# A change to a kernel

A Trainium2 kernel in raw Bass. Each change is traced through the code before it is run; then its result is given, and at the end why.

## The inputs

From the reference program:

~~~python
kernel_name = 'mk_conv_preact_d2_conv_nchw64_c01b0d'
~~~

The reference program's inputs, by name, type and shape:

~~~text
x: float32 [4, 64, 256, 256]
L0_conv_w_hidden: float32 [384, 64]
L0_conv_b_hidden: float32 [384]
L0_conv_w_dw: float32 [384, 3, 3]
L0_conv_b_dw: float32 [384]
L0_conv_w_proj: float32 [64, 128]
L0_conv_b_proj: float32 [64]
L0_conv_ln_w: float32 [128]
L0_conv_ln_b: float32 [128]
L1_conv_w_reduce: float32 [64, 64]
L1_conv_b_reduce: float32 [64]
L1_conv_bn_gamma: float32 [64]
L1_conv_bn_beta: float32 [64]
L1_conv_w_span: float32 [9, 64]
L1_conv_b_span: float32 [9]
L1_conv_w_conv2: float32 [64, 64, 3, 3]
L1_conv_b_conv2: float32 [64]
~~~

## The kernel

This version passes the check below. Parts that the changes do not touch are left out, as marked.

~~~python
from contextlib import ExitStack
import numpy as np
import concourse.bass as bass
from concourse import mybir
ALU = mybir.AluOpType
ACT = mybir.ActivationFunctionType
AX_X = mybir.AxisListType.X
F32 = mybir.dt.float32
F16 = mybir.dt.float16
BF16 = mybir.dt.bfloat16
EXP_AND_LN = 6
RMAX = bass.bass_isa.ReduceOp.max
P = 128
C = 64
W = 256
WP = W + 2
PATCH = 8
R = 8
KQ = 4 * C
KV = KQ + P
XTRA = 9
GN_EPS = 1e-5
LN_EPS = 1e-5
BN_EPS = 1e-5
WSCALE = 256.0
GCOL = 64
ORDER = [0, 2, 1, 3]
TAPS = [(dr, dc) for dr in (-1, 0, 1) for dc in (-1, 0, 1)]
def strips_of_layer1(strips):
    return (strips + 1 + 3) // 4 * 4
def build_program(nc, A, NI, S):
    NS = NI * S
    ROWS = NS * R
    NG = NS * 4
    NB = NS // 2
    N1 = strips_of_layer1(NS)
    Y1R = R * (N1 + 2) + 10
    y1 = nc.dram_tensor("y1_scratch", (C, Y1R, W), F32, kind="Internal").ap()
    v_rows = nc.dram_tensor("v_rows_scratch", (11, P), F32, kind="Internal").ap()
    k_stack = nc.dram_tensor("k_stack_scratch", (2, 4, 32, 3, 256), BF16, kind="Internal").ap()
    y1_by_parity = y1.rearrange("c (r two) w -> c two r w", two=2)
    out_by_parity = A["out"].rearrange("c (r two) w -> c two r w", two=2)
    with ExitStack() as ctx:
        def sb(name, shape, dt=F32):
            return ctx.enter_context(nc.sbuf_tensor(name, shape, dt))
        def sem(name):
            return ctx.enter_context(nc.semaphore(name))
        bank_pair = [ctx.enter_context(nc.psum_tensor(f"banks{i}", [P, 2, 512], F32)) for i in range(4)]
        bank = [bank_pair[i // 2][:, i % 2, :] for i in range(8)]
        gn_scale = sb("gn_scale", [P, 2, NI])
        gn_bias = sb("gn_bias", [P, 2, NI])
        pair_avg = sb("pair_avg", [P, P])
# ... lines 53 to 68 left out
        mean_w = sb("mean_w", [P, P])
        ln_wb = sb("ln_wb", [P, 2])
        proj_w = sb("proj_w", [P, C])
        proj_scale = sb("proj_scale", [P, C])
        proj_shift = sb("proj_shift", [P, C])
        b_proj = sb("b_proj", [P, 1])
        y_shift = sb("y_shift", [P, 1])
        tab0 = sb("tab0", [P, NS + 2, 6])
        x_stats = sb("x_stats", [P, NB, 24])
        with ExitStack() as ph:
            def tsb(name, shape, dt=F32):
                return ph.enter_context(nc.sbuf_tensor(name, shape, dt))
            wh = tsb("wh", [P, KV])
            w_dw = tsb("w_dw", [P, 9, KV])
            w_all = tsb("w_all", [P, 9, KV])
            bh = tsb("bh", [P, KV])
            bdw = tsb("bdw", [P, KV])
            bd = tsb("bd", [P, KV])
            btap = tsb("btap", [P, KV])
            b_hi = tsb("b_hi", [P, KV], F16)
            b_sel = tsb("b_sel", [P, 2])
            zrow = tsb("zrow", [C, 18, W])
            wmax = tsb("wmax", [P, 10])
            hid_w = tsb("hid_w", [P, P])
            hid_b = tsb("hid_b", [P, P])
            hid_b_hi = tsb("hid_b_hi", [P, P], F16)
            hid_tmp = tsb("hid_tmp", [P, P])
            row_sel = tsb("row_sel", [P, 4])
            idft_other = tsb("idft_other", [P, P])
            sums = tsb("sums", [P, 2])
            differences = tsb("differences", [P, 2])
            loaded = ph.enter_context(nc.semaphore("weights_loaded"))
            step = ph.enter_context(nc.semaphore("weight_step"))
            maxed = ph.enter_context(nc.semaphore("weight_max"))
            zeroed = ph.enter_context(nc.semaphore("zeros_made"))
            stored = ph.enter_context(nc.semaphore("zeros_stored"))
            turned = ph.enter_context(nc.semaphore("v_rows_turned"))
            v_loaded = ph.enter_context(nc.semaphore("v_rows_loaded"))
            transforms_loaded = ph.enter_context(nc.semaphore("transforms_loaded"))
            v_cleared = ph.enter_context(nc.semaphore("v_rows_cleared"))
            blk = ph.enter_context(nc.Block())
            loads = [(wh[:, 0:KQ], "wh"), (w_dw[:, :, 0:KQ], "w_dw"), (bh[:, 0:KQ], "b_hidden_rows"),
                     (bdw[:, 0:KQ], "w_dw_rows"), (bd[:, 0:KQ], "b_dw_rows"),
                     (b_sel[:], "b_sel"), (ln_wb[:], "ln_wb"), (proj_w[:], "w_projT"),
                     (wh[0:C, KQ:KV], "v_hiddenT"), (wh[C:P, KQ:KV], "v_hiddenT"),
# ... lines 114 to 116 left out
            def _(sp):
                with nc.allow_non_contiguous_dma(reason="eleven short rows, once"):
                    sp.dma_start(v_rows.rearrange("k p -> p k"), A["v_vecs"]).then_inc(turned, 16)
                for dst, name in loads:
                    sp.dma_start(dst, A[name]).then_inc(loaded, 16)
                with nc.allow_non_contiguous_dma(reason="short rows of the transforms, once"):
                    for part in range(2):
                        for half in range(2):
                            for to, of, n in ((0, 2 * half, 2), (2, 4 + 30 * half, 30)):
                                lo, src = C * part + 32 * half + to, C * part + of
                                sp.dma_start(dft[C * half:C * half + C, part, to:to + n],
                                             A["dft"][C * half:C * half + C, src:src + n]).then_inc(transforms_loaded, 16)
                                sp.dma_start(idft[lo:lo + n], A["idft"][src:src + n]).then_inc(transforms_loaded, 16)
                                sp.dma_start(imag_sign[lo:lo + n], A["imag_sign"][src:src + n])\
                                    .then_inc(transforms_loaded, 16)
                    sp.wait_ge(v_cleared, 1)
                    for part in range(2):
                        for half in range(2):
                            lo, src = C * part + 32 * half, C * (1 - part) + 2 * half
                            sp.dma_start(idft_other[lo:lo + 2], A["idft"][src:src + 2]).then_inc(transforms_loaded, 16)
                sp.wait_ge(transforms_loaded, 16 * 28)
                sp.wait_ge(turned, 16)
                sp.dma_start(w_dw[:, :, KQ:KV], v_rows[0:9].partition_broadcast(P)).then_inc(v_loaded, 16)
                sp.wait_ge(v_cleared, 1)
                for part in range(2):
                    p0 = C + 9 * part
                    sp.dma_start(bdw[p0:p0 + 9, KQ:KV], v_rows[0:9]).then_inc(v_loaded, 16)
                    sp.dma_start(bh[p0:p0 + 9, KQ:KV], v_rows[9].partition_broadcast(9)).then_inc(v_loaded, 16)
                    sp.dma_start(bd[p0 + 4:p0 + 5, KQ:KV], v_rows[10:11]).then_inc(v_loaded, 16)
                    for n, tap in enumerate((7, 1)):
                        sp.dma_start(row_sel[p0 + tap:p0 + tap + 1, 2 * n + part:2 * n + part + 1],
                                     A["b_sel"][p0 + tap:p0 + tap + 1, part:part + 1]).then_inc(v_loaded, 16)
                sp.wait_ge(zeroed, 1)
                sp.dma_start(y1[:, 0:R, :], zrow[:, 0:R, :]).then_inc(stored, 16)
                n = 16
                for r0 in range(R + ROWS, Y1R, 18):
                    k = min(18, Y1R - r0)
                    sp.dma_start(y1[:, r0:r0 + k, :], zrow[:, 0:k, :]).then_inc(stored, 16)
                    n += 16
                sp.wait_ge(stored, n)
            @blk.gpsimd
            def _(pool):
                for t in (bh, bdw, bd):
                    nc.gpsimd.memset(t[:, KQ:KV], 0.0)
                nc.gpsimd.memset(row_sel[:], 0.0)
                last = nc.gpsimd.memset(idft_other[:], 0.0)
                last.then_inc(v_cleared, 1)
                nc.gpsimd.memset(zrow[:], 0.0).then_inc(zeroed, 1)
                pool.wait_ge(maxed, 1)
                nc.gpsimd.partition_all_reduce(wmax[:, 6:8], wmax[:, 4:6], P, RMAX).then_inc(maxed, 1)
            @blk.vector
            def _(v):
                count = [0]
                def then(ins):
                    count[0] += 1
                    ins.then_inc(step, 1)
                    v.wait_ge(step, count[0])
                v.wait_ge(loaded, 16 * len(loads))
                v.wait_ge(v_loaded, 16 * 11)
                v.wait_ge(transforms_loaded, 16 * 28)
                then(v.memset(own_sign[:], 1.0))
                for half in range(2):
                    then(v.memset(own_sign[C + 32 * half:C + 32 * half + 2], -1.0))
                    for part in range(2):
                        lo = C * part + 32 * half
                        then(v.memset(imag_sign[lo:lo + 2], 1.0))
                then(v.scalar_tensor_tensor(idft[:], idft[:], own_sign[:, 0:1], idft_other[:], ALU.mult, ALU.add))
# ... lines 184 to 197 left out
                then(v.tensor_copy(hid_b[:], bh[:, KQ:KV]))
                then(v.scalar_tensor_tensor(hid_tmp[:], hid_w[:], -1.0, hid_w[:], ALU.mult, ALU.max))
                then(v.tensor_reduce(wmax[:, 8:9], hid_tmp[:], AX_X, ALU.max))
                then(v.scalar_tensor_tensor(hid_tmp[:], hid_b[:], -1.0, hid_b[:], ALU.mult, ALU.max))
                then(v.tensor_reduce(wmax[:, 9:10], hid_tmp[:], AX_X, ALU.max))
                then(v.tensor_tensor(wmax[:, 5:6], wmax[:, 8:9], wmax[:, 9:10], ALU.max))
                then(v.scalar_tensor_tensor(bh[:], btap[:], -1.0, btap[:], ALU.mult, ALU.max))
                then(v.tensor_reduce(wmax[:, 3:4], bh[:], AX_X, ALU.max))
                v.tensor_tensor(wmax[:, 4:5], wmax[:, 0:1], wmax[:, 3:4], ALU.max).then_inc(maxed, 1)
                v.wait_ge(maxed, 2)
                then(v.tensor_scalar(wmax[:, 7:8], wmax[:, 7:8], 1e-30, 1.0 / WSCALE, ALU.max, ALU.mult))
                then(v.reciprocal(wmax[:, 8:9], wmax[:, 7:8]))
                then(v.tensor_scalar(tap_w[:, 0:9], tap_w[:, 0:9], wmax[:, 7:8], None, ALU.mult))
                then(v.tensor_scalar(hid_w[:], hid_w[:], wmax[:, 8:9], None, ALU.mult))
                then(v.tensor_copy(hid_hi[:], hid_w[:]))
                then(v.memset(hid_lo_top[:], 0.0))
                then(v.tensor_tensor(hid_lo[0:C], hid_w[0:C], hid_hi[0:C], ALU.subtract))
                then(v.tensor_copy(hid_lo_top[0:C], hid_lo[0:C]))
                then(v.tensor_scalar(hid_b[:], hid_b[:], wmax[:, 8:9], None, ALU.mult))
# ... lines 217 to 231 left out
                then(v.tensor_copy(w_lo_pair[C:P], w_dw[C:P, 3:6, :]))
                then(v.tensor_copy(w_lo_one[0:C], w_dw[0:C, 6:8, :]))
                then(v.tensor_copy(w_lo_one[C:P, 0, :], w_dw[C:P, 8, :]))
                then(v.tensor_scalar(btap[:], btap[:], wmax[:, 0:1], None, ALU.mult))
                then(v.tensor_copy(b_hi[:], btap[:]))
                then(v.tensor_tensor(btap[:], btap[:], b_hi[:], ALU.subtract))
                then(v.tensor_scalar(btap[:], btap[:], b_sel[:, 1:2], None, ALU.mult))
                then(v.scalar_tensor_tensor(btap[:], b_hi[:], b_sel[:, 0:1], btap[:], ALU.mult, ALU.add))
                then(v.tensor_copy(w_lo_one[C:P, 1, :], btap[C:P]))
        def group_norm_params(blk_sems, v, layer, mv, tmp, i0, i1, averages):
            step, asked, answered, count = blk_sems
            images = slice(i0, i1)
            def then(ins):
                count[0] += 1
                ins.then_inc(step, 1)
                v.wait_ge(step, count[0])
            mean, var = mv[:, :, 0], mv[:, :, 1]
            then(v.tensor_tensor(tmp[:, 0, :], mean, mean, ALU.mult))
            then(v.tensor_tensor(tmp[:, 1, :], tmp[:, 0, :], var, ALU.add))
            then(v.tensor_copy(tmp[:, 0, :], mean))
            v.tensor_copy(tmp[:, 2, :], mean).then_inc(asked, 1)
            v.wait_ge(answered, 1)
            then(v.tensor_copy(tmp[:, 0:2, :], averages[:, 0:2 * (i1 - i0)].rearrange("p (a i) -> p a i", a=2)))
            then(v.tensor_tensor(tmp[:, 2, :], tmp[:, 0, :], tmp[:, 0, :], ALU.mult))
            then(v.tensor_tensor(tmp[:, 2, :], tmp[:, 1, :], tmp[:, 2, :], ALU.subtract))
            v.tensor_scalar(tmp[:, 2, :], tmp[:, 2, :], 0.0, GN_EPS, ALU.max, ALU.add).then_inc(asked, 1)
            v.wait_ge(answered, 2)
            then(v.reciprocal(gn_scale[:, layer, images], tmp[:, 2, :]))
            then(v.scalar_tensor_tensor(gn_bias[:, layer, images], tmp[:, 0, :], -1.0, gn_scale[:, layer, images],
                                        ALU.mult, ALU.mult))
            return then
        def group_norm_root(act, asked, answered, tmp):
            act.wait_ge(asked, 2)
            act.activation(tmp[:, 2, :], tmp[:, 2, :], ACT.Sqrt).then_inc(answered, 1)
        IT = NB // NI
        LEAD = 2 if NI > 1 else 0
        with ExitStack() as ph:
            CH = 2 * R
            NC = (IT + LEAD) // 2
            NST = CH * W // 512
            xc = ph.enter_context(nc.sbuf_tensor("xc", [P, 2, CH * W], F32))
            mv = ph.enter_context(nc.sbuf_tensor("mv", [P, 1, 2], F32))
            tmp = ph.enter_context(nc.sbuf_tensor("tmp", [P, 3, 1], F32))
            loaded = [ph.enter_context(nc.semaphore(f"chunk_loaded{i}")) for i in range(2)]
            used = ph.enter_context(nc.semaphore("chunk_used"))
            step = ph.enter_context(nc.semaphore("gn0_step"))
            asked = ph.enter_context(nc.semaphore("gn0_asked"))
            answered = ph.enter_context(nc.semaphore("gn0_answered"))
            blk = ph.enter_context(nc.Block())
            @blk.sync
            def _(sp):
                for i in range(NC):
                    if i >= 2:
                        sp.wait_ge(used, i - 1)
                    for h in range(2):
                        row = 1 + 2 * CH * i + CH * h
                        sp.dma_start(xc[C * h:C * h + C, i % 2, :].rearrange("p (r w) -> p r w", w=W),
                                     A["x"][:, row:row + CH, :]).then_inc(loaded[i % 2], 16)
            @blk.vector
            def _(v):
                for i in range(NC):
                    v.wait_ge(loaded[i % 2], 32 * (i // 2 + 1))
                    for n in range(NST):
                        last = v.bn_stats(x_stats[:, 2 * i + n // 4, 6 * (n % 4):6 * (n % 4) + 6],
                                          xc[:, i % 2, 512 * n:512 * n + 512])
                    last.then_inc(used, 1)
                v.wait_ge(used, NC)
                v.bn_aggr(mv[:, 0, :], x_stats[:, 0:IT, :].rearrange("p a k -> p (a k)")).then_inc(step, 1)
                v.wait_ge(step, 1)
                then = group_norm_params((step, asked, answered, [1]), v, 0, mv, tmp, 0, 1, bank[0])
                for col, src in ((0, gn_scale), (1, gn_bias)):
                    then(v.tensor_copy(tab0[:, 0:S, col:col + 1], src[:, 0:1, 0:1].to_broadcast([P, S, 1])))
            @blk.scalar
            def _(act):
                group_norm_root(act, asked, answered, tmp)
            @blk.tensor
            def _(pe):
                pe.wait_ge(asked, 1)
                for q in range(4):
                    for a in range(2):
                        made = pe.matmul(bank[0][32 * q:32 * q + 32, a:a + 1], pair_avg[:, 32 * q:32 * q + 32], tmp[:, a, :],
                                         start=True, stop=True)
                made.then_inc(answered, 1)
        y_stats = sb("y_stats", [P, NS * 2, 6])
        with ExitStack() as ph:
            def tsb(name, shape, dt=F32):
                return ph.enter_context(nc.sbuf_tensor(name, shape, dt))
            def tsem(name):
                return ph.enter_context(nc.semaphore(name))
            SL = R + 3
            SLP = R + 4
            xr = [tsb(f"xr{b}", [P, SL, W]) for b in range(2)]
            x_res = [tsb(f"x_res{b}", [P, R, 2 * GCOL]) for b in range(2)]
            xn = tsb("xn", [P, W, SLP])
            hi_all = tsb("hi_all", [P, WP, SLP], F16)
            hl_all = tsb("hl_all", [P, WP, SLP], F16)
# ... lines 328 to 345 left out
            eps = tsb("eps", [P, 1])
            xs = tsb("xs", [P, R * W])
            mv = tsb("mv0", [P, 1, 2])
            tmp = tsb("tmp0", [P, 3, 1])
            g_root = tsb("root0", [P, 4])
            ys = [tsb(f"ys{b}", [P, R, 2 * GCOL]) for b in range(2)]
            x_loaded = [tsem(f"x_loaded{b}") for b in range(2)]
            res_loaded = [tsem(f"res_loaded{b}") for b in range(2)]
            ind_loaded = tsem("ind_loaded")
            buffers_zeroed = tsem("buffers_zeroed")
            par_ready = tsem("par_ready")
            xn_made = tsem("xn_made")
            xn_masked = tsem("xn_masked")
            hi_made = tsem("hi_made")
            below_copied = tsem("below_copied")
            low_made = tsem("low_made")
            stacks_ready = tsem("stacks_ready")
            qk_conv = tsem("qk_conv")
            qk_copied = tsem("qk_copied")
# ... lines 365 to 402 left out
            def run(eng, body, tail=None):
                body(0, True, NI > 1, None, False)
                start = 1
                for n in range(1, NI + 1):
                    end = n * IT - 2 if n < NI else NB - 1
                    for i0, i1 in ((start, start + 1), (start + 1, end)):
                        if i0 < i1:
                            with eng.Fori(i0, i1) as i:
                                body(i, False, n < NI, None, False)
                    if n < NI:
                        with eng.Fori(end, end + 1) as i:
                            body(i, False, n < NI - 1, n, False)
                    start = n * IT - 1
                with eng.Fori(NB - 1, NB) as i:
                    body(i, False, False, None, True)
                if tail:
                    tail()
            @blk.sync
            def _(sp):
                def load(row, b):
                    sp.dma_start(xr[b][0:C, 1:SL, :], A["x"][:, bass.ds(row, R + 2), :]).then_inc(x_loaded[b], 16)
                    sp.dma_start(xr[b][C:P, 0:SL - 1, :], A["x"][:, bass.ds(row, R + 2), :]).then_inc(x_loaded[b], 16)
                def load_res(row, b):
                    for h in range(2):
                        sp.dma_start(x_res[b][C * h:C * h + C],
                                     A["x"][:, bass.ds(row, R), 2 * GCOL * h:2 * GCOL * h + 2 * GCOL]).then_inc(res_loaded[b], 16)
                def store(row, b):
                    for h in range(2):
                        sp.dma_start(y1[:, bass.ds(row, R), 2 * GCOL * h:2 * GCOL * h + 2 * GCOL],
                                     ys[b][C * h:C * h + C]).then_inc(y_stored[b], 16)
                def load_stats(row):
                    for h in range(2):
                        sp.dma_start(xs[C * h:C * h + C].rearrange("p (r w) -> p r w", w=W),
                                     A["x"][:, bass.ds(row + R * h, R), :]).then_inc(xs_loaded, 16)
                def body(i, first, stats, image, last):
                    if stats:
                        row = (i + (IT + LEAD)) * (2 * R) + 1
                        if first:
                            load_stats(row)
                        else:
                            row, read = sp.snap(row), sp.snap(i + 0)
                            sp.wait_ge(xs_read, read)
                            load_stats(row)
                    for b in range(2):
                        if not (last and b == 1):
                            of, halves_before = i * 2 * R + (b + 2) * R, i * 4 + 2 * b + 2
                            if not first:
                                of, halves_before = sp.snap(of), sp.snap(halves_before)
                            sp.wait_ge(xn_made, halves_before)
                            load(of, b)
                        if not (first and b == 0):
                            to, of_res, pairs_before = i * 2 * R + b * R, i * 2 * R + (b + 1) * R + 1, i * 4 + 2 * b
                            if not first:
                                to, of_res, pairs_before = sp.snap(to), sp.snap(of_res), sp.snap(pairs_before)
                            sp.wait_ge(pair_ready, pairs_before)
                            load_res(of_res, 1 - b)
                            store(to, 1 - b)
                sp.dma_start(ind[:], A["ind"]).then_inc(ind_loaded, 16)
                sp.wait_ge(buffers_zeroed, 1)
                for b in range(2):
                    load(R * b, b)
                    load_res(R * b + 1, b)
                run(sp, body)
                sp.wait_ge(pair_ready, 2 * NS)
                store(NS * R, 1)
                sp.wait_ge(y_stored[0], 16 * NS)
                sp.wait_ge(y_stored[1], 16 * NS)
                sp.wait_ge(x_loaded[0], 32 * (NS // 2) + 32)
                sp.wait_ge(res_loaded[0], 32 * (NS // 2) + 32)
            @blk.gpsimd
            def _(pool):
                nc.gpsimd.memset(eps[:], LN_EPS)
                for t in xr + [xn, hi_all, hl_all] + hi_ind + hi_side:
                    last = nc.gpsimd.memset(t[:], 0.0)
                last.then_inc(buffers_zeroed, 1)
                def low_parts(s, half):
                    pool.wait_ge(hi_made, s + 1)
                    if not isinstance(s, int) or s >= 1:
                        pool.wait_ge(stacks_ready, s + 0)
                    c0, c1 = W // 2 * half, W // 2 * half + W // 2
                    nc.gpsimd.tensor_tensor(hl_all[C:P, 1 + c0:1 + c1, 1:SL], xn[C:P, c0:c1, 0:SL - 1],
                                            hi_all[C:P, 1 + c0:1 + c1, 0:SL - 1], ALU.subtract).then_inc(low_made, 1)
                    pool.wait_ge(low_made, s * 2 + (half + 1))
                def imaginary(i, k, any_before):
                    pool.wait_ge(q_im_ready, i * 8 + k)
                    if any_before:
                        pool.wait_ge(u_step, i * 8 + (k - 1))
                    nc.gpsimd.tensor_tensor(u_im[:], q_im[:], k_swap[:], ALU.mult).then_inc(u_made, 1)
                    pool.wait_ge(u_made, i * 8 + k)
                    pool.wait_ge(k_read, i * 8 + k)
                    nc.gpsimd.tensor_tensor(u[:], u[:], u_im[:], ALU.add).then_inc(u_step, 1)
                def less_mean(i, k):
                    pool.wait_ge(means_ready, i * 8 + k)
                    u4 = u[:].rearrange("p (t c) -> p t c", t=4)
                    nc.gpsimd.tensor_tensor(u4, u4, u_mean[:].unsqueeze(2).to_broadcast([P, 4, P]), ALU.subtract)\
                        .then_inc(u_ready, 1)
                def body(i, first, stats, image, last):
                    for k in range(8):
                        if k % 4 == 2:
                            pool.wait_ge(u_ready, i * 8 + (k - 1))
                            low_parts(i * 2 + (k // 4 + 1), 0)
                        if not (first and k == 0):
                            imaginary(i, k, not (first and k == 1))
                            less_mean(i, k)
                        if k % 4 == 2:
                            pool.wait_ge(u_ready, i * 8 + k)
                            low_parts(i * 2 + (k // 4 + 1), 1)
                def tail():
                    imaginary(NB, 0, True)
                    less_mean(NB, 0)
                pool.wait_ge(xn_masked, 1)
                for half in range(2):
                    low_parts(0, half)
                run(pool, body, tail)
            @blk.tensor
            def _(pe):
                def conv(b, out, tile, before_last):
                    n = 0
                    def one(src, dc, w):
                        nonlocal n
                        px = src[:, 16 * tile + dc + 1:16 * tile + dc + 17, :].rearrange("p c r -> p (c r)")
# ... lines 524 to 534 left out
                def conv_v(b, cg, before_last):
                    n = 0
                    def one(src, dc, w):
                        nonlocal n
                        px = src[:, GCOL * cg + dc + 1:GCOL * cg + dc + 1 + GCOL, :].rearrange("p c r -> p (c r)")
# ... lines 540 to 592 left out
                def variance(i, k, any_before):
# ... lines 594 to 598 left out
                    last.then_inc(var_done, 1)
                def averages(image):
                    pe.wait_ge(gn_asked, 2 * image - 1)
                    for a in range(2):
# ... lines 603 to 742 left out
            def _(v):
# ... lines 744 to 792 left out
                def taps(i, k, n0, n1):
                    v_out = by_column(v_s[k % 4][:])
                    for n in range(n0, n1):
# ... lines 796 to 801 left out
                        v.scalar_tensor_tensor(v_out, hidden_v[:, 1 + dc:GCOL + 1 + dc, 1 + dr:R + 1 + dr], tap_w[:, t:t + 1],
                                               v_out, ALU.mult, ALU.add).then_inc(v_tapped, 1)
                def means(i, k):
                    v.wait_ge(u_step, i * 8 + k)
                    v.tensor_reduce(u_mean[:], u[:].rearrange("p (t c) -> p t c", t=4), AX_X, ALU.add).then_inc(u_summed, 1)
                    v.wait_ge(u_summed, i * 8 + k)
                    v.tensor_scalar(u_mean[:], u_mean[:], 1.0 / P, None, ALU.mult).then_inc(means_ready, 1)
                def finish(i, k):
# ... lines 810 to 821 left out
                    v.scalar_tensor_tensor(out, b_var[:].rearrange("p (c r) -> p r c", r=R), b_proj[:, 0:1],
                                           x_res[sb_][:, :, GCOL * m:GCOL * m + GCOL], ALU.add, ALU.add).then_inc(fin_read, 1)
                    v.wait_ge(fin_read, done)
                    v.tensor_tensor(out, out, t_n[:].rearrange("p (c r) -> p r c", r=R), ALU.add).then_inc(fin_step, 1)
                    v.wait_ge(fin_step, done)
                    v.bn_stats(y_stats[:, bass.ds(i * 4 + ((k - 2) // 2 - 1), 1), :].rearrange("p a k -> p (a k)"),
                               out).then_inc(pair_ready, 1)
                def x_chunk(i):
# ... lines 830 to 833 left out
                    last.then_inc(xs_read, 1)
                def then(ins):
                    gn_steps[0] += 1
                    ins.then_inc(gn_step, 1)
                    v.wait_ge(gn_step, gn_steps[0])
                def next_means(image):
                    mean, var = mv[:, :, 0], mv[:, :, 1]
                    v.wait_ge(xs_read, (image + 1) * IT - (IT + LEAD))
                    then(v.bn_aggr(mv[:, 0, :], x_stats[:, image * IT:image * IT + IT, :].rearrange("p a k -> p (a k)")))
                    then(v.tensor_tensor(tmp[:, 0, :], mean, mean, ALU.mult))
                    then(v.tensor_tensor(tmp[:, 1, :], tmp[:, 0, :], var, ALU.add))
                    v.tensor_copy(tmp[:, 0, :], mean).then_inc(gn_asked, 1)
                def next_variance(image):
                    v.wait_ge(gn_answered, 3 * image - 2)
                    v.tensor_copy(tmp[:, 0:2, :], b_v[:, 0:2].rearrange("p (a i) -> p a i", i=1)).then_inc(gn_step, 1)
                    gn_steps[0] += 1
                    v.wait_ge(gn_step, gn_steps[0])
                    then(v.tensor_tensor(tmp[:, 2, :], tmp[:, 0, :], tmp[:, 0, :], ALU.mult))
                    then(v.tensor_tensor(tmp[:, 2, :], tmp[:, 1, :], tmp[:, 2, :], ALU.subtract))
                    v.tensor_scalar(tmp[:, 2, :], tmp[:, 2, :], 0.0, GN_EPS, ALU.max, ALU.add).then_inc(gn_asked, 1)
                def next_params(image):
                    v.wait_ge(gn_answered, 3 * image)
# ... lines 856 to 894 left out
                        if k % 4 == 0:
                            masks(s, b)
                def tail():
                    product(NB, 0, True)
                    times_v(NB, 0, True)
                    means(NB, 0)
                    finish(NB, 0)
                    times_v(NB, 1, True)
                    finish(NB, 2)
                v.wait_ge(buffers_zeroed, 1)
                v.wait_ge(ind_loaded, 16)
                params(0, 0)
                params(1, 1)
                masks(0, 0)
                high_stacks(0, 0)
                high_below(0, 0)
                both_stacks(0, 0)
                run(v, body, tail)
        tab1 = sb("tab1", [P, N1 + 2, 10])
        wr = sb("wr", [P, P])
        with ExitStack() as ph:
            def tsb(name, shape, dt=F32):
                return ph.enter_context(nc.sbuf_tensor(name, shape, dt))
            def tsem(name):
                return ph.enter_context(nc.semaphore(name))
# ... lines 920 to 938 left out
            NQ = NS // 4
            @blk.sync
            def _(sp):
                for dst, name in ((wr[:], "w_reduceT"), (half_avg[:], "half_avg"), (vecs[:], "bn_vecs"),
                                  (tab1[:], "tab1")):
                    sp.dma_start(dst, A[name]).then_inc(w_loaded, 16)
                def load(i, b, first):
                    rows = [(i * 4 + b) * R + (R + 4 * h) for h in range(2)]
                    if not first:
                        rows = [sp.snap(row) for row in rows]
                        sp.wait_ge(r_made, i * 8 + 2 * (b - 3))
                    for h, row in enumerate(rows):
                        sp.dma_start(yc[b][C * h:C * h + C], y1[:, bass.ds(row, 4), :]).then_inc(y_loaded[b], 16)
                for b in range(4):
                    load(0, b, True)
                if NQ > 1:
                    with sp.Fori(1, NQ) as i:
                        for b in range(4):
                            load(i, b, False)
            @blk.scalar
            def _(act):
                group_norm_root(act, asked, answered, tmp)
                act.wait_ge(asked, 4)
                act.activation(acc[:, 7:8], acc[:, 7:8], ACT.Sqrt).then_inc(answered, 1)
            @blk.tensor
            def _(pe):
                pe.wait_ge(asked, 1)
                pe.matmul(bank[0][:, 0:2 * NI], pair_avg[:], tmp[:, 0:2, :].rearrange("p a i -> p (a i)"),
                          start=True, stop=True).then_inc(answered, 1)
                pe.wait_ge(scaled, 1)
                pe.matmul(bank[1][:, 0:NI], wr[:], gn_bias[:, 1, :], start=True, stop=True).then_inc(answered, 1)
                def products(img, j, b, first):
                    i = img * (NQ // NI) + j
                    pe.wait_ge(y_loaded[b], i * 32 + 32)
                    for h in range(2):
                        bk = 2 + 2 * (b % 2) + h
                        if not (first and b < 2):
                            pe.wait_ge(r_read, i * 8 + (2 * b + h - 3))
                        last = pe.matmul(bank[bk][:], wrs[:, img, :], yc[b][:, 2 * h:2 * h + 2, :].rearrange("p r w -> p (r w)"),
                                         start=True, stop=True)
                        last.then_inc(r_made, 1)
                for img in range(NI):
                    if img == 0:
                        for b in range(4):
                            products(0, 0, b, True)
                    j0 = 1 if img == 0 else 0
                    if NQ // NI > j0:
                        with pe.Fori(j0, NQ // NI) as j:
                            for b in range(4):
                                products(img, j, b, False)
                pe.wait_ge(asked, 3)
                pe.matmul(bank[1][:, 0:2], half_avg[:], acc[:, 0:2], start=True, stop=True).then_inc(answered, 1)
            @blk.vector
            def _(v):
                PERI = 2 * NS // NI
                for i in range(NI):
                    last = v.bn_aggr(mv[:, i, :], y_stats[:, PERI * i:PERI * i + PERI, :].rearrange("p a k -> p (a k)"))
                last.then_inc(step, 1)
                v.wait_ge(step, 1)
                v.tensor_scalar(mv[:, :, 0], mv[:, :, 0], y_shift[:, 0:1], None, ALU.subtract).then_inc(step, 1)
                v.wait_ge(step, 2)
                count = [2]
                then = group_norm_params((step, asked, answered, count), v, 1, mv, tmp, 0, NI, bank[0])
                then(v.tensor_scalar(const[:], gn_scale[:, 1, :], y_shift[:, 0:1], None, ALU.mult))
                then(v.tensor_tensor(gn_bias[:, 1, :], gn_bias[:, 1, :], const[:], ALU.subtract))
                v.wait_ge(w_loaded, 64)
                for i in range(NI):
                    last = v.tensor_scalar(wrs[:, i, :], wr[:], gn_scale[:, 1, i:i + 1], None, ALU.mult)
                last.then_inc(scaled, 1)
                with v.Fori(0, NQ) as i:
                    for b in range(4):
                        for h in range(2):
                            v.wait_ge(r_made, i * 8 + (2 * b + h + 1))
                            v.bn_stats(rst[:, bass.ds(i * 4 + b, 1), 6 * h:6 * h + 6].rearrange("p a k -> p (a k)"),
                                       bank[2 + 2 * (b % 2) + h][:]).then_inc(r_read, 1)
                v.wait_ge(r_read, 2 * NS)
                for i in range(NI):
                    last = v.bn_aggr(rmv[:, i, :], rst[:, S * i:S * i + S, :].rearrange("p a k -> p (a k)"))
                then(last)
                v.wait_ge(answered, 3)
                then(v.tensor_copy(const[:], bank[1][:, 0:NI]))
                then(v.tensor_tensor(rmv[:, :, 0], rmv[:, :, 0], const[:], ALU.add))
                then(v.tensor_scalar(rmv[:, :, 0], rmv[:, :, 0], vecs[:, 0:1], None, ALU.add))
                then(v.tensor_tensor(const[:], rmv[:, :, 0], rmv[:, :, 0], ALU.mult))
                then(v.tensor_tensor(rmv[:, :, 1], rmv[:, :, 1], const[:], ALU.add))
                then(v.tensor_reduce(acc[:, 0:2], rmv[:].rearrange("p i k -> p k i"), AX_X, ALU.add))
                v.tensor_copy(acc[:, 2:4], acc[:, 0:2]).then_inc(asked, 1)
                v.wait_ge(answered, 4)
                then(v.tensor_scalar(acc[:, 4:6], bank[1][:, 0:2], 1.0 / NI, None, ALU.mult))
                then(v.tensor_tensor(acc[:, 6:7], acc[:, 4:5], acc[:, 4:5], ALU.mult))
                then(v.tensor_tensor(acc[:, 7:8], acc[:, 5:6], acc[:, 6:7], ALU.subtract))
                v.tensor_scalar(acc[:, 7:8], acc[:, 7:8], 0.0, BN_EPS, ALU.max, ALU.add).then_inc(asked, 1)
                v.wait_ge(answered, 5)
                then(v.reciprocal(acc[:, 7:8], acc[:, 7:8]))
                then(v.tensor_tensor(bn_alpha[:], acc[:, 7:8], vecs[:, 1:2], ALU.mult))
                then(v.tensor_tensor(acc[:, 6:7], vecs[:, 0:1], acc[:, 4:5], ALU.subtract))
                then(v.scalar_tensor_tensor(bn_shift[:], acc[:, 6:7], bn_alpha[:, 0:1], vecs[:, 2:3], ALU.mult, ALU.add))
                for kind, src in ((0, gn_scale), (4, gn_bias)):
                    for i in range(NI):
                        lo = S * i + 1
                        then(v.tensor_copy(tab1[:, lo:lo + S, kind:kind + 4],
                                           src[:, 1:2, i:i + 1].to_broadcast([P, S, 4])))
                    nxt = tab1[C:P, 0:S * (NI - 1) + 1:S, :] if NI > 1 else tab1[C:P, 0:1, :]
                    for col in (1, 3):
                        then(v.tensor_copy(nxt[:, :, kind + col], src[C:P, 1, :]))
                    then(v.memset(tab1[C:P, S:NS + 1:S, kind + 2:kind + 3], 0.0))
                    then(v.memset(tab1[0:C, S:NS + 1:S, kind + 3:kind + 4], 0.0))
        with ExitStack() as ph:
            def tsb(name, shape, dt=F32):
                return ph.enter_context(nc.sbuf_tensor(name, shape, dt))
            def tsem(name):
                return ph.enter_context(nc.semaphore(name))
# ... lines 1051 to 1128 left out
                def store(r, b):
                    for h in range(2):
                        sp.dma_start(out_by_parity[:, h, bass.ds(r, 4), :], by_row(res[b][C * h:C * h + C]))\
                            .then_inc(out_stored[b], 16)
# ... lines 1133 to 1185 left out
            def _(pool):
                for t in x_mid + x_up + x_down + z:
                    last = nc.gpsimd.memset(t[:], 0.0)
                last.then_inc(zeroed, 1)
                for t in kern_parts + [sel_f, span_b]:
                    last = nc.gpsimd.memset(t[:], 0.0)
                last.then_inc(zeroed, 1)
                def body(i, first):
                    for k in range(4):
                        if not (first and k < 3):
                            b = (k - 3) % 2
                            pool.wait_ge(resid_added[0], i * 4 + (k - 2))
                            pool.wait_ge(resid_added[1], i * 4 + (k - 2))
                            pool.wait_ge(log2_ready, i * 4 + (k - 2))
                            nc.gpsimd.tensor_tensor(res[b][:], res[b][:], ab2[b][:], ALU.add).then_inc(out_ready, 1)
                        for n in range(6):
                            pool.wait_ge(prod_ready, i * 36 + (9 * k + n + 2))
                            if n == 0 and not (first and k == 0):
                                pool.wait_ge(x_step, i * 8 + 2 * k)
                            if n:
                                pool.wait_ge(pool_step, i * 24 + (6 * k + n))
                            nc.gpsimd.tensor_tensor(part_sum[:], prod[0][:] if n == 0 else part_sum[:], prod[n + 1][:], ALU.add)\
                                .then_inc(pool_step, 1)
                run1(pool, body)
# ... lines 1210 to 1288 left out
                def params(u, b):
                    act.copy(par[b][:], tab1[:, bass.ds(u, 1), :].rearrange("p a k -> p (a k)")).then_inc(par_ready, 1)
# ... lines 1291 to 1478 left out
    row, patch, col = m % 8, m // 64, m // 8 % 8
# ... lines 1480 to 1498 left out
    tab0 = np.ones((P, NS + 2, 6))
# ... lines 1500 to 1535 left out
def kernel(**inputs):
# ... lines 1537 to 1540 left out
    NI, _, H, _ = x.shape
    S = H // R
# ... lines 1543 to 1553 left out
    rows = np.zeros((P, KQ), x.dtype)
# ... lines 1555 to 1588 left out
    A, feeds = {}, {}
    for name, a in arrays.items():
        feeds[f"in_{name}_dram"] = a
        A[name] = nc.dram_tensor(f"in_{name}_dram", a.shape, mybir.dt.from_np(a.dtype), kind="ExternalInput").ap()
    A["out"] = nc.dram_tensor("out_0_dram", (C, R * N1, W), F32, kind="ExternalOutput").ap()
# ... lines 1594 to 1598 left out
~~~

## The check

Each version is built for the chip and then run in the instruction-level simulator with its race detector on. The run must end, and the outputs must be finite and agree with the reference within bounds. A version can fail by a data race, a semaphore race, a deadlock, NaN or inf, wrong values, a read of memory that it has not written, or a refusal by the build. The simulator fills memory that was never written with NaN and refuses most reads of bytes that still belong to an earlier tile. The race detector takes semaphore waits and drains, with what follows from them, as order. Queue order serves between TensorE's matmuls and transposes, except in the row-tile case below; on another engine it does not order a compute instruction's write after an earlier compute instruction's read, whatever the distance. It also counts as data races, when nothing orders them, two engines on one PSUM bank and 32-partition quadrant, reads included; two matmuls from different row tiles of one tiling mode into one bank and quadrant; and two Pool instructions in which different Q7 cores both read or both write the same 16 partitions, the cores being counted from each operand's start partition. A wait on an engine's compute instruction covers its earlier compute instructions. Most reads of SBUF or PSUM bytes last written under another tensor's name are refused, padding included.

## Change 1, to the kernel above

~~~diff
--- before.py
+++ after.py
@@ -75,6 +75,33 @@
         y_shift = sb("y_shift", [P, 1])
         tab0 = sb("tab0", [P, NS + 2, 6])
         x_stats = sb("x_stats", [P, NB, 24])
+        def group_norm_params(blk_sems, v, layer, mv, tmp, i0, i1, averages):
+            step, asked, answered, count = blk_sems
+            images = slice(i0, i1)
+            def then(ins):
+                count[0] += 1
+                ins.then_inc(step, 1)
+                v.wait_ge(step, count[0])
+            mean, var = mv[:, :, 0], mv[:, :, 1]
+            then(v.tensor_tensor(tmp[:, 0, :], mean, mean, ALU.mult))
+            then(v.tensor_tensor(tmp[:, 1, :], tmp[:, 0, :], var, ALU.add))
+            then(v.tensor_copy(tmp[:, 0, :], mean))
+            v.tensor_copy(tmp[:, 2, :], mean).then_inc(asked, 1)
+            v.wait_ge(answered, 1)
+            then(v.tensor_copy(tmp[:, 0:2, :], averages[:, 0:2 * (i1 - i0)].rearrange("p (a i) -> p a i", a=2)))
+            then(v.tensor_tensor(tmp[:, 2, :], tmp[:, 0, :], tmp[:, 0, :], ALU.mult))
+            then(v.tensor_tensor(tmp[:, 2, :], tmp[:, 1, :], tmp[:, 2, :], ALU.subtract))
+            v.tensor_scalar(tmp[:, 2, :], tmp[:, 2, :], 0.0, GN_EPS, ALU.max, ALU.add).then_inc(asked, 1)
+            v.wait_ge(answered, 2)
+            then(v.reciprocal(gn_scale[:, layer, images], tmp[:, 2, :]))
+            then(v.scalar_tensor_tensor(gn_bias[:, layer, images], tmp[:, 0, :], -1.0, gn_scale[:, layer, images],
+                                        ALU.mult, ALU.mult))
+            return then
+        def group_norm_root(act, asked, answered, tmp):
+            act.wait_ge(asked, 2)
+            act.activation(tmp[:, 2, :], tmp[:, 2, :], ACT.Sqrt).then_inc(answered, 1)
+        IT = NB // NI
+        LEAD = 2 if NI > 1 else 0
         with ExitStack() as ph:
             def tsb(name, shape, dt=F32):
                 return ph.enter_context(nc.sbuf_tensor(name, shape, dt))
@@ -87,7 +114,6 @@
             btap = tsb("btap", [P, KV])
             b_hi = tsb("b_hi", [P, KV], F16)
             b_sel = tsb("b_sel", [P, 2])
-            zrow = tsb("zrow", [C, 18, W])
             wmax = tsb("wmax", [P, 10])
             hid_w = tsb("hid_w", [P, P])
             hid_b = tsb("hid_b", [P, P])
@@ -100,8 +126,18 @@
             loaded = ph.enter_context(nc.semaphore("weights_loaded"))
             step = ph.enter_context(nc.semaphore("weight_step"))
             maxed = ph.enter_context(nc.semaphore("weight_max"))
-            zeroed = ph.enter_context(nc.semaphore("zeros_made"))
-            stored = ph.enter_context(nc.semaphore("zeros_stored"))
+            CH = 2 * R
+            NC = (IT + LEAD) // 2
+            NST = CH * W // 512
+            NXC = 4
+            xc = tsb("xc", [P, NXC, CH * W])
+            mv = tsb("mv", [P, 1, 2])
+            tmp = tsb("tmp", [P, 3, 1])
+            chunk_loaded = [ph.enter_context(nc.semaphore(f"chunk_loaded{i}")) for i in range(NXC)]
+            chunk_used = ph.enter_context(nc.semaphore("chunk_used"))
+            gn_step = ph.enter_context(nc.semaphore("gn0_step"))
+            asked = ph.enter_context(nc.semaphore("gn0_asked"))
+            answered = ph.enter_context(nc.semaphore("gn0_answered"))
             turned = ph.enter_context(nc.semaphore("v_rows_turned"))
             v_loaded = ph.enter_context(nc.semaphore("v_rows_loaded"))
             transforms_loaded = ph.enter_context(nc.semaphore("transforms_loaded"))
@@ -146,14 +182,6 @@
                     for n, tap in enumerate((7, 1)):
                         sp.dma_start(row_sel[p0 + tap:p0 + tap + 1, 2 * n + part:2 * n + part + 1],
                                      A["b_sel"][p0 + tap:p0 + tap + 1, part:part + 1]).then_inc(v_loaded, 16)
-                sp.wait_ge(zeroed, 1)
-                sp.dma_start(y1[:, 0:R, :], zrow[:, 0:R, :]).then_inc(stored, 16)
-                n = 16
-                for r0 in range(R + ROWS, Y1R, 18):
-                    k = min(18, Y1R - r0)
-                    sp.dma_start(y1[:, r0:r0 + k, :], zrow[:, 0:k, :]).then_inc(stored, 16)
-                    n += 16
-                sp.wait_ge(stored, n)
             @blk.gpsimd
             def _(pool):
                 for t in (bh, bdw, bd):
@@ -161,16 +189,41 @@
                 nc.gpsimd.memset(row_sel[:], 0.0)
                 last = nc.gpsimd.memset(idft_other[:], 0.0)
                 last.then_inc(v_cleared, 1)
-                nc.gpsimd.memset(zrow[:], 0.0).then_inc(zeroed, 1)
                 pool.wait_ge(maxed, 1)
                 nc.gpsimd.partition_all_reduce(wmax[:, 6:8], wmax[:, 4:6], P, RMAX).then_inc(maxed, 1)
+            @blk.scalar
+            def _(act):
+                for i in range(NC):
+                    if i >= NXC:
+                        act.wait_ge(chunk_used, i - NXC + 1)
+                    for h in range(2):
+                        row = 1 + 2 * CH * i + CH * h
+                        act.dma_start(xc[C * h:C * h + C, i % NXC, :].rearrange("p (r w) -> p r w", w=W),
+                                      A["x"][:, row:row + CH, :]).then_inc(chunk_loaded[i % NXC], 16)
+                group_norm_root(act, asked, answered, tmp)
+            @blk.tensor
+            def _(pe):
+                pe.wait_ge(asked, 1)
+                for q in range(4):
+                    for a in range(2):
+                        made = pe.matmul(bank[0][32 * q:32 * q + 32, a:a + 1], pair_avg[:, 32 * q:32 * q + 32], tmp[:, a, :],
+                                         start=True, stop=True)
+                made.then_inc(answered, 1)
             @blk.vector
             def _(v):
                 count = [0]
+                def chunks(i0, i1):
+                    for i in range(i0, min(i1, NC)):
+                        v.wait_ge(chunk_loaded[i % NXC], 32 * (i // NXC + 1))
+                        for n in range(NST):
+                            last = v.bn_stats(x_stats[:, 2 * i + n // 4, 6 * (n % 4):6 * (n % 4) + 6],
+                                              xc[:, i % NXC, 512 * n:512 * n + 512])
+                        last.then_inc(chunk_used, 1)
                 def then(ins):
                     count[0] += 1
                     ins.then_inc(step, 1)
                     v.wait_ge(step, count[0])
+                chunks(0, 2)
                 v.wait_ge(loaded, 16 * len(loads))
                 v.wait_ge(v_loaded, 16 * 11)
                 v.wait_ge(transforms_loaded, 16 * 28)
@@ -204,6 +257,7 @@
                 then(v.scalar_tensor_tensor(bh[:], btap[:], -1.0, btap[:], ALU.mult, ALU.max))
                 then(v.tensor_reduce(wmax[:, 3:4], bh[:], AX_X, ALU.max))
                 v.tensor_tensor(wmax[:, 4:5], wmax[:, 0:1], wmax[:, 3:4], ALU.max).then_inc(maxed, 1)
+                chunks(2, 4)
                 v.wait_ge(maxed, 2)
                 then(v.tensor_scalar(wmax[:, 7:8], wmax[:, 7:8], 1e-30, 1.0 / WSCALE, ALU.max, ALU.mult))
                 then(v.reciprocal(wmax[:, 8:9], wmax[:, 7:8]))
@@ -238,80 +292,13 @@
                 then(v.tensor_scalar(btap[:], btap[:], b_sel[:, 1:2], None, ALU.mult))
                 then(v.scalar_tensor_tensor(btap[:], b_hi[:], b_sel[:, 0:1], btap[:], ALU.mult, ALU.add))
                 then(v.tensor_copy(w_lo_one[C:P, 1, :], btap[C:P]))
-        def group_norm_params(blk_sems, v, layer, mv, tmp, i0, i1, averages):
-            step, asked, answered, count = blk_sems
-            images = slice(i0, i1)
-            def then(ins):
-                count[0] += 1
-                ins.then_inc(step, 1)
-                v.wait_ge(step, count[0])
-            mean, var = mv[:, :, 0], mv[:, :, 1]
-            then(v.tensor_tensor(tmp[:, 0, :], mean, mean, ALU.mult))
-            then(v.tensor_tensor(tmp[:, 1, :], tmp[:, 0, :], var, ALU.add))
-            then(v.tensor_copy(tmp[:, 0, :], mean))
-            v.tensor_copy(tmp[:, 2, :], mean).then_inc(asked, 1)
-            v.wait_ge(answered, 1)
-            then(v.tensor_copy(tmp[:, 0:2, :], averages[:, 0:2 * (i1 - i0)].rearrange("p (a i) -> p a i", a=2)))
-            then(v.tensor_tensor(tmp[:, 2, :], tmp[:, 0, :], tmp[:, 0, :], ALU.mult))
-            then(v.tensor_tensor(tmp[:, 2, :], tmp[:, 1, :], tmp[:, 2, :], ALU.subtract))
-            v.tensor_scalar(tmp[:, 2, :], tmp[:, 2, :], 0.0, GN_EPS, ALU.max, ALU.add).then_inc(asked, 1)
-            v.wait_ge(answered, 2)
-            then(v.reciprocal(gn_scale[:, layer, images], tmp[:, 2, :]))
-            then(v.scalar_tensor_tensor(gn_bias[:, layer, images], tmp[:, 0, :], -1.0, gn_scale[:, layer, images],
-                                        ALU.mult, ALU.mult))
-            return then
-        def group_norm_root(act, asked, answered, tmp):
-            act.wait_ge(asked, 2)
-            act.activation(tmp[:, 2, :], tmp[:, 2, :], ACT.Sqrt).then_inc(answered, 1)
-        IT = NB // NI
-        LEAD = 2 if NI > 1 else 0
-        with ExitStack() as ph:
-            CH = 2 * R
-            NC = (IT + LEAD) // 2
-            NST = CH * W // 512
-            xc = ph.enter_context(nc.sbuf_tensor("xc", [P, 2, CH * W], F32))
-            mv = ph.enter_context(nc.sbuf_tensor("mv", [P, 1, 2], F32))
-            tmp = ph.enter_context(nc.sbuf_tensor("tmp", [P, 3, 1], F32))
-            loaded = [ph.enter_context(nc.semaphore(f"chunk_loaded{i}")) for i in range(2)]
-            used = ph.enter_context(nc.semaphore("chunk_used"))
-            step = ph.enter_context(nc.semaphore("gn0_step"))
-            asked = ph.enter_context(nc.semaphore("gn0_asked"))
-            answered = ph.enter_context(nc.semaphore("gn0_answered"))
-            blk = ph.enter_context(nc.Block())
-            @blk.sync
-            def _(sp):
-                for i in range(NC):
-                    if i >= 2:
-                        sp.wait_ge(used, i - 1)
-                    for h in range(2):
-                        row = 1 + 2 * CH * i + CH * h
-                        sp.dma_start(xc[C * h:C * h + C, i % 2, :].rearrange("p (r w) -> p r w", w=W),
-                                     A["x"][:, row:row + CH, :]).then_inc(loaded[i % 2], 16)
-            @blk.vector
-            def _(v):
-                for i in range(NC):
-                    v.wait_ge(loaded[i % 2], 32 * (i // 2 + 1))
-                    for n in range(NST):
-                        last = v.bn_stats(x_stats[:, 2 * i + n // 4, 6 * (n % 4):6 * (n % 4) + 6],
-                                          xc[:, i % 2, 512 * n:512 * n + 512])
-                    last.then_inc(used, 1)
-                v.wait_ge(used, NC)
-                v.bn_aggr(mv[:, 0, :], x_stats[:, 0:IT, :].rearrange("p a k -> p (a k)")).then_inc(step, 1)
-                v.wait_ge(step, 1)
-                then = group_norm_params((step, asked, answered, [1]), v, 0, mv, tmp, 0, 1, bank[0])
+                chunks(4, NC)
+                v.wait_ge(chunk_used, NC)
+                v.bn_aggr(mv[:, 0, :], x_stats[:, 0:IT, :].rearrange("p a k -> p (a k)")).then_inc(gn_step, 1)
+                v.wait_ge(gn_step, 1)
+                then_gn = group_norm_params((gn_step, asked, answered, [1]), v, 0, mv, tmp, 0, 1, bank[0])
                 for col, src in ((0, gn_scale), (1, gn_bias)):
-                    then(v.tensor_copy(tab0[:, 0:S, col:col + 1], src[:, 0:1, 0:1].to_broadcast([P, S, 1])))
-            @blk.scalar
-            def _(act):
-                group_norm_root(act, asked, answered, tmp)
-            @blk.tensor
-            def _(pe):
-                pe.wait_ge(asked, 1)
-                for q in range(4):
-                    for a in range(2):
-                        made = pe.matmul(bank[0][32 * q:32 * q + 32, a:a + 1], pair_avg[:, 32 * q:32 * q + 32], tmp[:, a, :],
-                                         start=True, stop=True)
-                made.then_inc(answered, 1)
+                    then_gn(v.tensor_copy(tab0[:, 0:S, col:col + 1], src[:, 0:1, 0:1].to_broadcast([P, S, 1])))
         y_stats = sb("y_stats", [P, NS * 2, 6])
         with ExitStack() as ph:
             def tsb(name, shape, dt=F32):
@@ -352,6 +339,7 @@
             x_loaded = [tsem(f"x_loaded{b}") for b in range(2)]
             res_loaded = [tsem(f"res_loaded{b}") for b in range(2)]
             ind_loaded = tsem("ind_loaded")
+            edges_stored = tsem("edges_stored")
             buffers_zeroed = tsem("buffers_zeroed")
             par_ready = tsem("par_ready")
             xn_made = tsem("xn_made")
@@ -462,7 +450,14 @@
                 for b in range(2):
                     load(R * b, b)
                     load_res(R * b + 1, b)
+                n = 0
+                for r0, r1 in ((0, R), (R + ROWS, Y1R)):
+                    for row in range(r0, r1, XTRA):
+                        rows = min(XTRA, r1 - row)
+                        sp.dma_start(y1[:, row:row + rows, :], A["x"][:, 1 + ROWS:1 + ROWS + rows, :]).then_inc(edges_stored, 16)
+                        n += 16
                 run(sp, body)
+                sp.wait_ge(edges_stored, n)
                 sp.wait_ge(pair_ready, 2 * NS)
                 store(NS * R, 1)
                 sp.wait_ge(y_stored[0], 16 * NS)
@@ -471,10 +466,6 @@
                 sp.wait_ge(res_loaded[0], 32 * (NS // 2) + 32)
             @blk.gpsimd
             def _(pool):
-                nc.gpsimd.memset(eps[:], LN_EPS)
-                for t in xr + [xn, hi_all, hl_all] + hi_ind + hi_side:
-                    last = nc.gpsimd.memset(t[:], 0.0)
-                last.then_inc(buffers_zeroed, 1)
                 def low_parts(s, half):
                     pool.wait_ge(hi_made, s + 1)
                     if not isinstance(s, int) or s >= 1:
@@ -901,6 +892,17 @@
                     finish(NB, 0)
                     times_v(NB, 1, True)
                     finish(NB, 2)
+                v.memset(eps[:], LN_EPS)
+                for b in range(2):
+                    v.memset(xr[b][0:C, 0, :], 0.0)
+                    v.memset(xr[b][C:P, SL - 1, :], 0.0)
+                    v.memset(hi_side[b][C:P, W:WP, :], 0.0)
+                    for col in (0, WP - 1):
+                        v.memset(hi_ind[b][C:P, col, :], 0.0)
+                for t in (hi_all, hl_all):
+                    for col in (0, WP - 1):
+                        v.memset(t[:, col, :], 0.0)
+                v.memset(xn[:, :, SL:SLP], 0.0).then_inc(buffers_zeroed, 1)
                 v.wait_ge(buffers_zeroed, 1)
                 v.wait_ge(ind_loaded, 16)
                 params(0, 0)
~~~

### Trace

1. The hunks, in order.
 - `group_norm_params`, `group_norm_root`, `IT` and `LEAD` move ahead of the weights phase, unchanged.
 - `zrow`, `zeroed` and `stored` go. `xc` with `NXC = 4` slots, `mv`, `tmp`, four `chunk_loaded`, `chunk_used`, `gn_step`, `asked` and `answered` join the weights scope.
 - Sync loses the zero stores into `y1`; Pool loses the `zrow` memset.
 - Scalar issues the chunk loads and then runs the root; Tensor runs the pair averages into `bank[0]`; Vector interleaves `chunks(...)`.
 - The separate statistics block disappears and its work ends the weights block.
 - In the attention phase `edges_stored` is new, and `y1` edges are copied from rows of `A["x"]`.
 - Pool's whole-tensor memsets become Vector memsets of strips of `eps`, `xr`, `hi_side`, `hi_ind`, `hi_all`, `hl_all` and `xn`.

2. Names and scopes. Vector's weight steps use `step` with its own `count`, while the statistics use `gn_step` with `[1]`. The `bn_aggr` increments `gn_step` to 1, so the next `then` inside `group_norm_params` expects 2. The new name `then_gn` does not replace the local `then`. `loaded` remains the weights semaphore and the chunks use `chunk_loaded`. No counter is shared.

3. Chunk ring. Take S = 32 and more than one image as an example: IT = 16, LEAD = 2, NC = 9. Chunks 0 to 3 load at once. Chunk 4 waits `chunk_used >= 1`, chunk 5 waits 2, and chunk 8 waits 5. Slot 0 holds chunks 0, 4 and 8, and Vector waits 32, 64 and 96 on `chunk_loaded[0]`. Could chunk 4's increments meet the wait for chunk 0? Chunk 4 is issued only after `chunk_used` is 1, which follows Vector's wait at 32. Each load overwrites a slot whose last `bn_stats` has incremented `chunk_used`, and a wait on that instruction covers the seven before it. The ring is ordered.

4. Can the ring deadlock against the weights? `chunks(0, 2)` needs only Scalar's loads. Sync waits for `turned`, `v_cleared` and transfers it issued itself, none of which depends on Vector. `chunks(2, 4)` stands between the increment of `maxed` to 1 and the wait for 2; Pool can answer during that time. `chunks(4, NC)` frees slots in order: Scalar's wait for chunk 8 is met after chunk 4. No cycle appears.

5. Statistics. Chunk i writes `x_stats` rows 2i and 2i + 1; NST is 16·256/512 = 8, so n // 4 is 0 or 1. Chunk 8 reaches row 17 = IT + LEAD − 1. Vector waits `chunk_used >= NC` before `bn_aggr` reads rows 0 to IT − 1. The same-engine read after write that the Trainium skill's VectorE page warns about is closed by that wait.

6. Is `pair_avg` in place for Tensor now that no block boundary stands between? Part of the `loads` list is left out. If it is among those loads, the chain closes: Vector waits `loaded` for the full list, then increments `asked`, and Tensor waits `asked >= 1`. The printed lines show no other loader. `answered` gets 1 from Tensor; Scalar waits `asked >= 2`, which Vector sends only after `answered >= 1`. So `answered` values 1 and 2 have one source each. Vector reads `bank[0]` after Tensor's last matmul and no other printed instruction in the block uses a bank.

7. Space in the weights phase. `xc` takes 4·4096·4 = 65,536 bytes a partition; `zrow` gave back 18,432. `w_dw` and `w_all` are 13,824 each, and the other printed temporaries about 11 KiB. The phase comes to about 103 KiB above the persistent tensors, part of whose list is left out. The printed persistent tensors are small, against about 208 KiB usable, so a refusal is not indicated, but the total cannot be formed.

8. `y1` edges. Strip stores start at `to` = R for strip 0 and end at NS·R + R = R + ROWS. The edge copies cover [0, R) and [R + ROWS, Y1R), which do not meet them. For NS a multiple of four N1 = NS + 4, so the second range is 50 rows: five copies of 9 and one of 5, plus one for the first range. n is 112, and `sp.wait_ge(edges_stored, n)` follows the run. The readers are in later blocks.

9. Are the source rows in bounds and zero? The last strip load begins at `of` = ROWS and takes R + 2 = 10 rows, so x extends at least to ROWS + 10. The copy reads from 1 + ROWS for at most 9 rows, also ending at ROWS + 10. Their contents are prepared in lines left out; these are the rows below the last image, where layer zero's own padding must lie. Zeros fit.

10. `xr`. Loads write `xr[b][0:C, 1:SL]` and `xr[b][C:P, 0:SL - 1]`; the memsets write row 0 of the lower half and row SL − 1 of the upper. Together all 11 rows are written. Sync waits `buffers_zeroed` before loading, as before. `xn` has 12 rows: the new memset gives row 11, and normalisation of an `xr` slice can give rows 0 to 10. Its body is left out.

11. `hl_all` is the riskiest. Pool writes `hl_all[C:P, 1 + c0:1 + c1, 1:SL]`, rows 1 to 10. Rows 0 and 11 of the interior columns in partitions C:P were zero from the old memset and have no printed writer now. Does anything read them? `low_parts` waits `stacks_ready`, so a copy into stacks reads `hl_all`. The real rows in the lower half are 1 to 10, and three shifts of eight rows need exactly 1:9, 2:10 and 3:11. Row 0 or 11 matters only if a copy takes the full height. `both_stacks` and `high_stacks` are left out, so this is open without evidence of such a read.

12. `hi_ind` and `hi_side`. Columns 0 and WP − 1 of `hi_ind[C:P]`, and columns W and W + 1 of `hi_side[C:P]`, are cleared. These are what an interior indicator and a two-column shift leave unwritten. The other columns belong to left-out copies.

13. Order of the new memsets. All run on Vector, the last increments `buffers_zeroed`, and Vector waits for it before `params`. Pool begins at `xn_masked`, which follows Vector's masks. The increment covers earlier memsets, `eps` included. Operands are ordinary SBUF slices starting at partition 0 or 64, legal for a Vector memset.

14. Forecast. No printed line gives a race, a shared-semaphore fault or a cycle. The riskiest access is the stack copy from `hl_all` in step 11; the ten rows written by `low_parts` match the ten rows the three shifts need. The remaining risk is an unwritten read there, or in the left-out indicator copies. A pass is the more probable result.

Verdict before the run: it passes the check (chance of passing: 73 in 100).

### Result

The version passed the check. It also gave the right result on a Trainium2 chip.

## Why change 1 passed

A near version failed with a data race:

~~~text
RaceCondition: Serialization hazard (Pool instruction with Q7 core 4 writing SBUF partitions 64-79 then Pool instruction with Q7 core 0 writing SBUF partitions 64-79): the earlier instruction is Pool instruction #12 and engine Pool is only synchronized with Pool instructions through #11 when the current instruction issues; two Q7 cores both reading, or both writing, the same 16 SBUF partitions at the same time can corrupt data and hang the Pool engine (seen on trn2 hardware). Make the Pool engine wait for the earlier instruction's completion before it issues the current one.
Earlier instruction:
I-1058 :  PL Memset out=[dt.float32@eps_set:[[1, 128], [1, 1]]] mode=Const constant=925353388 
[cut]
~~~

From that version to this one:

~~~diff
--- before.py
+++ after.py
@@ -467,15 +467,4 @@
             @blk.gpsimd
             def _(pool):
-                nc.gpsimd.memset(eps[:], LN_EPS)
-                for b in range(2):
-                    nc.gpsimd.memset(xr[b][0:C, 0, :], 0.0)
-                    nc.gpsimd.memset(xr[b][C:P, SL - 1, :], 0.0)
-                    nc.gpsimd.memset(hi_side[b][C:P, W:WP, :], 0.0)
-                    for col in (0, WP - 1):
-                        nc.gpsimd.memset(hi_ind[b][C:P, col, :], 0.0)
-                for t in (hi_all, hl_all):
-                    for col in (0, WP - 1):
-                        nc.gpsimd.memset(t[:, col, :], 0.0)
-                nc.gpsimd.memset(xn[:, :, SL:SLP], 0.0).then_inc(buffers_zeroed, 1)
                 def low_parts(s, half):
                     pool.wait_ge(hi_made, s + 1)
@@ -904,4 +893,15 @@
                     times_v(NB, 1, True)
                     finish(NB, 2)
+                v.memset(eps[:], LN_EPS)
+                for b in range(2):
+                    v.memset(xr[b][0:C, 0, :], 0.0)
+                    v.memset(xr[b][C:P, SL - 1, :], 0.0)
+                    v.memset(hi_side[b][C:P, W:WP, :], 0.0)
+                    for col in (0, WP - 1):
+                        v.memset(hi_ind[b][C:P, col, :], 0.0)
+                for t in (hi_all, hl_all):
+                    for col in (0, WP - 1):
+                        v.memset(t[:, col, :], 0.0)
+                v.memset(xn[:, :, SL:SLP], 0.0).then_inc(buffers_zeroed, 1)
                 v.wait_ge(buffers_zeroed, 1)
                 v.wait_ge(ind_loaded, 16)
~~~

The rule comes from the message: two Pool instructions in which different Q7 cores write the same 16 partitions need a wait on the earlier one.

In the near version Pool ran `nc.gpsimd.memset(eps[:], LN_EPS)`, whose operand starts at partition 0, so core 4 writes partitions 64-79. A later memset whose operand starts at `C` gives partitions 64-79 to core 0. The later instruction is cut from the message; it is likely `xr[0][C:P, SL - 1, :]`. The bytes differ, yet the cores share the 16 partitions, and only the final memset carried an increment.

Here the same strips are `v.memset(...)` on Vector, which has no Q7 cores. They are disjoint, and `v.memset(xn[:, :, SL:SLP], 0.0).then_inc(buffers_zeroed, 1)` followed by `v.wait_ge(buffers_zeroed, 1)` covers all of them. The starting kernel kept these memsets on Pool safely because each covered a whole tensor from partition 0, giving every memset the same core map.

Pool still mixes starts: `low_parts` operands begin at `C`, while `imaginary` and `less_mean` begin at 0. `pool.wait_ge(u_ready, ...)` before each `low_parts` in `body` (the two calls before `run` follow no other Pool compute instruction of that block), and `pool.wait_ge(low_made, s * 2 + (half + 1))` after it, keep those apart.

The trace in hindsight. The forecast was right. Step 13 decided it: Vector owns the memsets, and the last increment covers them. It never asked what Pool would have risked, and no step examined the changing start partitions around `low_parts`, so that hazard went unexamined.
Step 7 is false in its sum: "about 103 KiB" recounts to 65,536 + 27,648 + 10,832 + 20 = 104,036 bytes, 101.6 KiB.
Steps 6, 9, 10, 11 and 12 rested on left-out lines; the three shifts in step 11 were a guess. The pass settles for the checker that nothing unwritten is read and that the build fits; the chip run gave the right result.

To carry over. When whole-tensor Pool memsets are narrowed to strips, or moved between engines, compare the start partitions of successive Pool operands: an operand that starts at 0 and reaches past partition 63, followed by one that starts at 64, puts different Q7 cores on the same partitions, and where both are written, or both read, Pool needs a wait or an explicit drain between them.
